# A change to a kernel

A Trainium2 kernel in raw Bass. Each change is traced through the code before it is run; then its result is given, and at the end why.

## The inputs

From the reference program:

~~~python
kernel_name = 'mk_adaln_ffn_d1_seqx_r4_8bed85'
~~~

The reference program's inputs, by name, type and shape:

~~~text
x: float32 [64, 64, 1024]
cond_128: float32 [64, 128]
fside_S_0: float32 [64]
L0_cond_weight: float32 [64, 16, 9]
L0_cond_c_weight: float32 [64, 128]
L0_ffn_gate: float32 [8, 16]
L0_ffn_kernel: float32 [1024, 1024]
L0_ffn_bias: float32 [1024]
L0_ffn_lora_A: float32 [16, 32, 1024]
L0_ffn_lora_B: float32 [16, 1024, 32]
L0_ffn_lora_A_shared: float32 [32, 1024]
L0_ffn_lora_B_shared: float32 [1024, 32]
~~~

## The kernel

This version passes the check below.

~~~python
import numpy as np
import concourse.bass as bass
from concourse import mybir
from contextlib import ExitStack
F32 = mybir.dt.float32
F32R = mybir.dt.float32r
ALU = mybir.AluOpType
ACT = mybir.ActivationFunctionType
AX = mybir.AxisListType
P = 128
NS, C, L = 64, 64, 1024
D = 1024
G, CG, TAPS = 4, 16, 9
CD = 128
NL, R = 16, 32
NB = 8
SB = NS // NB
J = 8
CL, CH = 4, 4
M = L // J
MB = M + 1
HALO = TAPS // 2
KC = 8
TT = SB * C // P
NG = SB * G
CHUNKS = 8
XSTART = [0, 16, 32, 48, 65, 81, 97, 113, MB]
XHALF = 528
XSTAGE = 17 * NG
CONVS = 2 * G
CBANKS = 3
R8 = 8
RQ = R // R8
STACK = 3 * R
POOL_X = (0, 2, 4, 6)
def adaln_ffn(nc, x, cond, cond_bias, conv_w, cond_w, gate, kern, bias,
              lora_a, lora_b, lora_as, lora_bs, out):
    b_scratch = nc.dram_tensor("b_scratch", [2, NB, R, D], F32, kind="Internal").ap()
    x_v = x.rearrange("n (g ch cl) l -> (n g) ch cl l", g=G, ch=CH)
    out_v = out.rearrange("n (g ch cl) l -> (n g) ch cl l", g=G, ch=CH)
    kern_v = kern.rearrange("(ma mm jh jl) d -> ma jh mm (jl d)", ma=4, mm=32, jh=4)
    la_v = lora_a.rearrange("n (r q) l -> (n r) q l", q=RQ)
    ctx = ExitStack()
    with ctx:
        def sb(name, shape, dt=F32):
            return ctx.enter_context(nc.sbuf_tensor(name, shape, dt))
        def ps(name, shape):
            return ctx.enter_context(nc.psum_tensor(name, shape, F32))
        def sem(name):
            return ctx.enter_context(nc.semaphore(name))
        def early(*specs):
            with ExitStack() as own:
                return [own.enter_context(nc.sbuf_tensor(*s)) for s in specs]
        la, lb = early(("la", [P, RQ, L], F32), ("lb", [P, NL, J, R], F32))
        lb_ord, be = early(("lb_ord", [P, J * RQ, NL, R8], F32), ("be", [P, RQ, D], F32R))
        w_hi = sb("w_hi", [P, KC, D], F32R)
        bs_rep, = early(("bs_rep", [P, J, 3, R], F32))
        w_raw, = early(("w_raw", [P, KC, D], F32))
        w_lo = sb("w_lo", [P, KC, D], F32R)
        la_lo, = early(("la_lo", [P, KC, RQ, P], F32R))
        y_hi = sb("y_hi", [P, KC * CL * CH, NG], F32R)
        y_lo = sb("y_lo", [P, KC * CL * CH, NG], F32R)
        x_hi = sb("x_hi", [P, G, MB, SB], F32R)
        x_lo = sb("x_lo", [P, G, MB, SB], F32R)
        x_in = sb("x_in", [P, CL, L + 2 * HALO])
        la_hi, = early(("la_hi", [P, KC, RQ, P], F32R))
        lbt, = early(("lbt", [P, RQ, D], F32))
        res = sb("res", [P, CL, D])
        t_hi = sb("t_hi", [P, 2, G, P], F32R)
        t_lo = sb("t_lo", [P, 2, G, P], F32R)
        x_stage = sb("x_stage", [P, 2, XSTAGE])
        cond_nat, cw_nat, cond_t, cw_rep, gmix_st = early(
            ("cond_nat", [NS, CD], F32), ("cw_nat", [C, CD], F32), ("cond_t", [CD, NS], F32),
            ("cw_rep", [P, G, P], F32), ("gmix_st", [P, 2, NB * R8], F32R))
        y_add = sb("y_add", [P, 2, 512])
        y_stage = sb("y_stage", [P, 2, 512])
        as_st, = early(("as_st", [P, L], F32R))
        bias_all = sb("bias_all", [P, D])
        a_eff = sb("a_eff", [P, NB, KC, R])
        taps, = early(("taps", [P, C, 2 * J], F32))
        b_cur = sb("b_cur", [P, D], F32R)
        as_rep, = early(("as_rep", [P, L], F32))
        ax_st = sb("ax_st", [P, 512], F32R)
        ax_sum = sb("ax_sum", [R, 512])
        bs_st, = early(("bs_st", [P, D], F32R))
        a_cur = sb("a_cur", [P, KC, 2, R], F32R)
        bs_nat = sb("bs_nat", [P, J, R])
        sb("bs_st_rest", [P, 256])
        ctx_all = sb("ctx_all", [P, G, NS])
        ident = sb("ident", [P, P])
        gate_nat = sb("gate_nat", [NB, NL])
        gate_rep = sb("gate_rep", [NB, NL, R8])
        diag = sb("diag", [P, R8])
        gmix = sb("gmix", [P, NB, R8])
        bias_nat = sb("bias_nat", [G, CG])
        bias_col = sb("bias_col", [P, G])
        bias_rep = sb("bias_rep", [G, P])
        main = [ps(f"main{i}", [P, D]) for i in range(2)]
        conv = [ps(f"conv{i}", [P, 512]) for i in range(CBANKS)]
        rank = ps("rank", [P, 512])
        taps_zero, halo_zero, ident_ready = sem("taps_zero"), sem("halo_zero"), sem("ident_ready")
        taps_in, ctx_in, bs_in, as_in = sem("taps_in"), sem("ctx_in"), sem("bs_in"), sem("as_in")
        gate_cp = sem("gate_cp")
        gate_in, la_in = sem("gate_in"), [sem(f"la_in{ma}") for ma in range(4)]
        lb_in = [sem(f"lb_in{h}") for h in range(2)]
        kern_in = [sem(f"kern_in{ma}") for ma in range(4)]
        gmix_hi, gmix_lo = sem("gmix_hi"), sem("gmix_lo")
        bias_in, cbias_in = sem("bias_in"), sem("cbias_in")
        thi_done, tlo_done = sem("thi_done"), sem("tlo_done")
        gate_tr, bias_rep_done, bcol_done = sem("gate_tr"), sem("bias_rep_done"), sem("bcol_done")
        ctx_tr, ctx_cp, ctx_mm, ctx_done = sem("ctx_tr"), sem("ctx_cp"), sem("ctx_mm"), sem("ctx_done")
        bs_cp, bs_tr, bs_hi, bs_lo = sem("bs_cp"), sem("bs_tr"), sem("bs_hi"), sem("bs_lo")
        as_hi, as_lo = sem("as_hi"), sem("as_lo")
        w_mm, w_sum, whi_done, wlo_done = sem("w_mm"), sem("w_sum"), sem("whi_done"), [sem(f"wlo_done{i}") for i in range(2)]
        diag_done, gmix_done = sem("diag_done"), sem("gmix_done")
        lahi_done, lalo_done, lb_ordered = sem("lahi_done"), sem("lalo_done"), sem("lb_ordered")
        a_mm, a_done = sem("a_mm"), sem("a_done")
        lb_tr, lbt_done, be_mm = sem("lb_tr"), sem("lbt_done"), sem("be_mm")
        be_hi, be_lo, be_out = sem("be_hi"), sem("be_lo"), sem("be_out")
        x_first = [sem(f"x_first{i}") for i in range(2)]
        x_loaded, xt_done, xhi_done, xlo_done = sem("x_loaded"), sem("xt_done"), sem("xhi_done"), sem("xlo_done")
        xlo_pool = sem("xlo_pool")
        conv_ready, conv_free, y_turned = sem("conv_ready"), sem("conv_free"), sem("y_turned")
        yhi_done, ylo_done = sem("yhi_done"), sem("ylo_done")
        ylo_own = sem("ylo_own")
        ahi_done, acur_done, b_loaded = sem("ahi_done"), sem("acur_done"), sem("b_loaded")
        ax_ready, ax_half, ax_summed = sem("ax_ready"), sem("ax_half"), sem("ax_summed")
        axhi_done, axlo_done = sem("axhi_done"), sem("axlo_done")
        tile_done, main_free = sem("tile_done"), sem("main_free")
        res_ready = sem("res_ready")
        stored = [sem(f"stored{c}") for c in range(TT)]
        block = ctx.enter_context(nc.Block())
        def y_part(y, mh, g):
            return y[:, mh * 64:(mh + 1) * 64, :].rearrange("p q (n g) -> p q n g", g=G)[:, :, :, g]
        def y_turn(i):
            return y_stage[:, i % 2, :].rearrange("p (q n) -> p q n", n=SB)
        def x_chunk(t, c):
            m0, m1 = XSTART[c], XSTART[c + 1]
            return t[:, :, m0:m1, :].rearrange("p g m n -> p m g n")
        def x_turn(c):
            m = XSTART[c + 1] - XSTART[c]
            return x_stage[:, c % 2, 0:m * NG].rearrange("p (m n g) -> p m g n", n=SB, g=G)
        def toeplitz(t, i):
            at = (J - 1 - i % J) * CG
            return t[:, i // J, :, at:at + CG].rearrange("p g (l h) -> p g l h", h=CH)
        def toeplitz_in(i):
            return taps[:, :, i].rearrange("p (g h l) -> p g l h", g=G, h=CH)
        def bs_cols(t, h):
            return t.rearrange("q (p j) -> q j p", j=J)[:, 4 * h:4 * h + 4, :]
        def bs_turned(t):
            return t.rearrange("q (j p) -> q j p", j=4)
        def a_out(k):
            return main[k // 4][:, (k % 4) * 256:(k % 4 + 1) * 256]
        def la_chunk(k):
            return (la[:, :, (k // 2) * 256:(k // 2 + 1) * 256]
                    .rearrange("p q (m h l) -> p q h m l", h=4, l=2)[:, :, :, :, k % 2])
        def la_turned(t, k):
            return t[:, k, :, :].rearrange("p q (h m) -> p q h m", h=4)
        def ordered(t, jl):
            return t.rearrange("p (q l h m) -> p q l h m", l=2, h=4, m=32)[:, :, jl]
        def natural(t, jl):
            return t.rearrange("p (q m h l) -> p q h m l", m=32, h=4, l=2)[:, :, :, :, jl]
        def lb_part(n4):
            ns = slice(4 * n4, 4 * n4 + 4)
            return (lb_ord[:, :, ns, :].rearrange("p (j q) n r -> p n j q r", q=RQ),
                    lb[:, ns, :, :].rearrange("p n j (r q) -> p n j q r", q=RQ))
        def w_bank(m):
            return rank if m < 8 else conv[(m - 8) % CBANKS]
        def y_split(b, i):
            if i % G == 3:
                return ylo_own, b * 2 + (i // G + 1)
            return ylo_done, b * (CONVS - 2) + (i + 1 - i // G)
        def x_split(b, c):
            if not isinstance(b, int):
                return xlo_done, (b - 1) * CHUNKS + (c + 1 + CHUNKS - len(POOL_X))
            if c in POOL_X:
                return xlo_pool, sum(1 for i in POOL_X if i <= c)
            return xlo_done, c + 1 - sum(1 for i in POOL_X if i <= c)
        def load_x(eng, b):
            for ch in range(CH):
                rows = x_v[bass.ds(b * NG, NG), ch, :, :]
                eng.dma_start(x_in[ch * NG:(ch + 1) * NG, :, HALO:HALO + L], rows).then_inc(x_loaded, 16)
        @block.sync
        def _(sp):
            sp.dma_start(gate_nat[:, :], gate).then_inc(gate_in, 16)
            for ma in range(4):
                cols = slice(ma * 256, (ma + 1) * 256)
                sp.dma_start(la[:, :, cols], la_v[:, :, cols]).then_inc(la_in[ma], 16)
                if ma == 1:
                    sp.dma_start(cond_nat[:, :], cond).then_inc(ctx_in, 16)
                    sp.dma_start(cw_nat[:, :], cond_w).then_inc(ctx_in, 16)
                    sp.dma_start(bs_nat[:, :, :], lora_bs.rearrange("(p j) r -> p j r", j=J)).then_inc(bs_in, 16)
                    sp.dma_start(bias_nat[:, :], cond_bias.rearrange("(g c) -> g c", g=G)).then_inc(cbias_in, 16)
            def load_first(half):
                at, end = ((0, XHALF), (XHALF, L))[half]
                for ch in range(CH):
                    sp.dma_start(x_in[ch * NG:(ch + 1) * NG, :, HALO + at:HALO + end],
                                 x_v[0:NG, ch, :, at:end]).then_inc(x_first[half], 16)
            load_first(0)
            sp.wait_ge(taps_zero, 1)
            for j in range(J):
                sp.dma_start(taps[j:P:J, :, J - 1 - j:J - 1 - j + TAPS],
                             conv_w.rearrange("o c k -> c o k")).then_inc(taps_in, 16)
            load_first(1)
            for h in range(2):
                ns = slice(8 * h, 8 * h + 8)
                sp.dma_start(lb[:, ns, :, :].rearrange("p n j r -> p n (j r)"),
                             lora_b[ns].rearrange("n (p j) r -> p n (j r)", j=J)).then_inc(lb_in[h], 16)
            for q in range(3):
                sp.dma_start(as_rep[q * R:(q + 1) * R, :], lora_as).then_inc(as_in, 16)
            sp.wait_ge(bs_tr, 1)
            for ma in range(4):
                for jh in range(4):
                    sp.dma_start(w_raw[jh * 32:(jh + 1) * 32, 2 * ma:2 * ma + 2, :].rearrange("m j d -> m (j d)"),
                                 kern_v[ma, jh]).then_inc(kern_in[ma], 16)
            for q in range(RQ):
                sp.wait_ge(be_hi, 2 * q + 2)
                sp.wait_ge(be_lo, 2 * q + 2)
                for h in range(2):
                    sp.dma_start(b_scratch[h].rearrange("b (r q) d -> (b r) q d", q=RQ)[:, q, :],
                                 be[h * 64:(h + 1) * 64, q, :].bitcast(F32)).then_inc(be_out, 16)
            sp.wait_ge(w_mm, 2 * KC)
            sp.dma_start(bias_all[:, :], bias.partition_broadcast(P)).then_inc(bias_in, 16)
            sp.wait_ge(be_out, 16 * 2 * RQ)
            def load_b(b):
                for q, part in enumerate((0, 1, 0)):
                    sp.dma_start(b_cur[q * R:(q + 1) * R, :].bitcast(F32).rearrange("r (a d) -> r a d", a=1),
                                 b_scratch[part, bass.ds(b, 1), :, :].rearrange("a r d -> r a d")).then_inc(b_loaded, 16)
            def store(b):
                for cl in range(TT):
                    sp.wait_ge(main_free, b * TT + (cl + 3))
                    for ch in range(CH):
                        sp.dma_start(out_v[bass.ds(b * NG, NG), ch, cl, :],
                                     res[ch * NG:(ch + 1) * NG, cl, :]).then_inc(stored[cl], 16)
            sp.wait_ge(tlo_done, 2 * J)
            load_b(0)
            sp.wait_ge(res_ready, TT)
            sp.wait_ge(xt_done, CHUNKS)
            load_x(sp, 1)
            store(0)
            with sp.Fori(1, NB - 1) as b:
                sp.wait_ge(tile_done, b * TT)
                load_b(b)
                sp.wait_ge(res_ready, b * TT + TT)
                sp.wait_ge(xt_done, b * CHUNKS + CHUNKS)
                load_x(sp, b + 1)
                store(b)
            sp.wait_ge(tile_done, (NB - 1) * TT)
            load_b(NB - 1)
            store(NB - 1)
            for cl in range(TT):
                sp.wait_ge(stored[cl], 16 * CH * NB)
        @block.gpsimd
        def _(pool):
            nc.gpsimd.memset(ident[:, :], 0.0).then_inc(ident_ready, 1)
            nc.gpsimd.memset(x_in[:, :, 0:HALO], 0.0).then_inc(halo_zero, 1)
            nc.gpsimd.memset(x_in[:, :, HALO + L:], 0.0).then_inc(halo_zero, 1)
            pool.wait_ge(ident_ready, 1)
            nc.gpsimd.affine_select(out=ident[:, :], in_=ident[:, :], compare_op=ALU.not_equal, fill=1.0,
                                    base=0, pattern=[[-1, P]], channel_multiplier=1).then_inc(ident_ready, 1)
            pool.wait_ge(bs_in, 16)
            nc.gpsimd.tensor_copy(bs_rep[:, :, :, :], bs_nat[:, :, :].unsqueeze(2).broadcast_to([P, J, 3, R])).then_inc(bs_cp, 1)
            for c in POOL_X:
                pool.wait_ge(xhi_done, c + 1)
                nc.gpsimd.tensor_tensor(x_chunk(x_lo, c), x_turn(c), x_chunk(x_hi, c).bitcast(F32),
                                        ALU.subtract).then_inc(xlo_pool, 1)
            def a_lo(b):
                pool.wait_ge(ahi_done, b + 1)
                nc.gpsimd.tensor_tensor(
                    a_cur[:, :, 1, :].rearrange("p (a k) r -> p a k r", a=1),
                    a_eff[:, bass.ds(b, 1), :, :],
                    a_cur[:, :, 0, :].bitcast(F32).rearrange("p (a k) r -> p a k r", a=1),
                    ALU.subtract).then_inc(acur_done, 1)
            def y_los(b):
                for i in range(CONVS):
                    mh, g = i // G, i % G
                    if g == 3:
                        continue
                    pool.wait_ge(yhi_done, b * CONVS + (i + 1))
                    nc.gpsimd.tensor_tensor(y_part(y_lo, mh, g), y_turn(i),
                                            y_part(y_hi, mh, g).bitcast(F32), ALU.subtract).then_inc(ylo_done, 1)
            def residual(cl):
                nc.gpsimd.tensor_tensor(res[:, cl, :], x_in[:, cl, HALO:HALO + L], bias_all[:, :],
                                        ALU.add).then_inc(res_ready, 1)
            y_los(0)
            for k in range(0, KC, 2):
                pool.wait_ge(whi_done, k + 1)
                nc.gpsimd.tensor_tensor(w_lo[:, k, :], w_raw[:, k, :], w_hi[:, k, :].bitcast(F32),
                                        ALU.subtract).then_inc(wlo_done[0], 1)
                if k == 4:
                    a_lo(0)
            pool.wait_ge(bias_in, 16)
            pool.wait_ge(be_mm, 2 * RQ)
            for cl in range(TT):
                residual(cl)
            with pool.Fori(1, NB) as b:
                a_lo(b)
                y_los(b)
                pool.wait_ge(x_loaded, b * 64)
                for cl in range(TT):
                    pool.wait_ge(stored[cl], b * 64)
                    residual(cl)
        @block.scalar
        def _(act):
            def xhi(b, c):
                if c == 0 and not isinstance(b, int):
                    act.wait_ge(conv_ready, b * CONVS)
                act.wait_ge(xt_done, b * CHUNKS + (c + 1))
                nc.scalar.activation(x_chunk(x_hi, c), x_turn(c), ACT.Copy).then_inc(xhi_done, 1)
            def yhi(b, i):
                act.wait_ge(y_turned, b * CONVS + (i + 1))
                nc.scalar.activation(y_part(y_hi, i // G, i % G), y_turn(i), ACT.Copy).then_inc(yhi_done, 1)
            def ahi(b):
                nc.scalar.activation(a_cur[:, :, 0, :].rearrange("p (a k) r -> p a k r", a=1),
                                     a_eff[:, bass.ds(b, 1), :, :], ACT.Copy).then_inc(ahi_done, 1)
            def ax_hi(b):
                act.wait_ge(ax_ready, b + 1)
                nc.scalar.activation(ax_sum[:, :], rank[R:2 * R, :], ACT.Copy).then_inc(ax_half, 1)
                act.wait_ge(ax_summed, b + 1)
                for q in range(2):
                    nc.scalar.activation(ax_st[q * R:(q + 1) * R, :], ax_sum[:, :], ACT.Copy).then_inc(axhi_done, 1)
            def whi(k):
                act.wait_ge(w_sum, 2 * k + 2)
                nc.scalar.activation(w_hi[:, k, :], w_raw[:, k, :], ACT.Copy).then_inc(whi_done, 1)
            act.wait_ge(gmix_done, 1)
            nc.scalar.activation(gmix_st[:, 0, :], gmix[:, :, :].rearrange("p b r -> p (b r)"), ACT.Copy).then_inc(gmix_hi, 1)
            for k in range(KC):
                if k % 2 == 0:
                    act.wait_ge(la_in[k // 2], 16)
                nc.scalar.activation(la_turned(la_hi, k), la_chunk(k), ACT.Copy).then_inc(lahi_done, 1)
            act.wait_ge(bs_tr, 1)
            for h in range(2):
                nc.scalar.activation(bs_cols(bs_st[0:STACK, :], h), bs_turned(conv[1 + h][0:STACK, :]),
                                     ACT.Copy).then_inc(bs_hi, 1)
            def t_his(i0, i1):
                for i in range(i0, i1):
                    nc.scalar.activation(toeplitz(t_hi, i), toeplitz_in(i), ACT.Copy).then_inc(thi_done, 1)
            def a_copies(k0, k1):
                for k in range(k0, k1):
                    act.wait_ge(a_mm, (k | 1) + 1)
                    nc.scalar.activation(a_eff[:, :, k, :].rearrange("p b (r q) -> p q b r", q=RQ),
                                         a_out(k).rearrange("p (q b r) -> p q b r", q=RQ, b=NB), ACT.Copy).then_inc(a_done, 1)
            xhi(0, 0)
            xhi(0, 1)
            act.wait_ge(taps_in, 16 * J)
            t_his(0, J)
            xhi(0, 2)
            xhi(0, 3)
            t_his(J, 2 * J)
            xhi(0, 4)
            xhi(0, 5)
            a_copies(0, 4)
            xhi(0, 6)
            yhi(0, 0)
            xhi(0, 7)
            yhi(0, 1)
            a_copies(4, KC)
            act.wait_ge(lalo_done, KC)
            for i in range(4):
                yhi(0, 2 + i)
                act.wait_ge(lb_in[i // 2], 16)
                dst, src = lb_part(i)
                nc.scalar.activation(dst, src, ACT.Copy).then_inc(lb_ordered, 1)
            act.wait_ge(as_in, 48)
            for jl in range(2):
                nc.scalar.activation(ordered(as_st[0:STACK, :], jl), natural(as_rep[0:STACK, :], jl),
                                     ACT.Copy).then_inc(as_hi, 1)
            def lb_copy(q):
                act.wait_ge(lb_tr, q + 1)
                nc.scalar.activation(lbt[:, q, :].rearrange("s (p j) -> s j p", j=J),
                                     main[q % 2][:, :].rearrange("s (j p) -> s j p", j=J), ACT.Copy).then_inc(lbt_done, 1)
            yhi(0, 6)
            lb_copy(0)
            yhi(0, 7)
            for q in range(1, RQ):
                lb_copy(q)
            for i in range(2 * RQ):
                act.wait_ge(be_mm, i + 1)
                nc.scalar.activation(be[0:64, i // 2, (i % 2) * 512:(i % 2 + 1) * 512],
                                     conv[i % CBANKS][0:NB * R8, :], ACT.Copy).then_inc(be_hi, 1)
                if i % 2 == 1 and i < 7:
                    whi(i // 2)
            whi(3)
            act.wait_ge(be_out, 16 * 2 * RQ)
            whi(4)
            whi(5)
            act.wait_ge(w_mm, 2 * KC)
            act.wait_ge(a_done, KC)
            ahi(0)
            whi(6)
            whi(7)
            ax_hi(0)
            with act.Fori(1, NB) as b:
                for c in range(CHUNKS):
                    xhi(b, c)
                act.wait_ge(ax_ready, b)
                ahi(b)
                act.wait_ge(tile_done, b * TT)
                for i in range(CONVS):
                    yhi(b, i)
                ax_hi(b)
        @block.vector
        def _(dve):
            dve.sem_inc(main_free, 2)
            dve.sem_inc(conv_free, CONVS)
            def xturn(b, c):
                if isinstance(b, int):
                    if c % 4 == 0:
                        dve.wait_ge(x_first[c // 4], 64)
                elif c == 0:
                    dve.wait_ge(x_loaded, b * 64)
                if c >= 2:
                    dve.wait_ge(*x_split(b, c - 2))
                elif not isinstance(b, int):
                    dve.wait_ge(*x_split(b, c - 2))
                m = XSTART[c + 1] - XSTART[c]
                blocks = x_in[:, :, :].rearrange("p c (m j) -> p m c j", j=J)[:, XSTART[c]:XSTART[c + 1]]
                nc.vector.transpose(x_stage[:, c % 2, 0:m * NG].rearrange("p (m s) -> p m s", s=NG),
                                    blocks).then_inc(xt_done, 1)
            def xlo(b, c):
                dve.wait_ge(xhi_done, b * CHUNKS + (c + 1))
                nc.vector.tensor_tensor(x_chunk(x_lo, c), x_turn(c), x_chunk(x_hi, c).bitcast(F32),
                                        ALU.subtract).then_inc(xlo_done, 1)
            def x_steps(b, c0, c1):
                for c in range(c0, c1):
                    xturn(b, c)
                    if c > c0:
                        xlo(b, c - 1)
                xlo(b, c1 - 1)
            def y_steps(b, between=()):
                def turn(i):
                    if i >= 2 or not isinstance(b, int):
                        dve.wait_ge(*(y_split(b, i - 2) if i >= 2 else y_split(b - 1, i - 2 + CONVS)))
                    dve.wait_ge(conv_free, b * CONVS + (i + 1 + CONVS))
                    src = y_add[:, i % 2, :].rearrange("p (a m n) -> p a n m", a=2, n=SB)
                    dst = y_stage[:, i % 2, :].rearrange("p (a q n) -> p a n q", a=2, n=SB)
                    nc.vector.transpose(dst, src).then_inc(y_turned, 1)
                def split(i):
                    dve.wait_ge(yhi_done, b * CONVS + (i + 1))
                    mh, g = i // G, i % G
                    nc.vector.tensor_tensor(y_part(y_lo, mh, g), y_turn(i), y_part(y_hi, mh, g).bitcast(F32),
                                            ALU.subtract).then_inc(ylo_own, 1)
                for i in range(CONVS):
                    g = i % G
                    dve.wait_ge(conv_ready, b * CONVS + (i + 1))
                    if i >= 2 or not isinstance(b, int):
                        dve.wait_ge(y_turned, b * CONVS + (i - 1))
                    term = ctx_all[:, g, bass.ds(b * SB, SB)].unsqueeze(1).broadcast_to([P, 64, SB])
                    nc.vector.tensor_tensor(y_add[:, i % 2, :].rearrange("p (m n) -> p m n", n=SB),
                                            conv[i % CBANKS][:, :].rearrange("p (m n) -> p m n", n=SB),
                                            term, ALU.add).then_inc(conv_free, 1)
                    if i >= 1:
                        turn(i - 1)
                    if i == G:
                        split(G - 1)
                    if i < len(between):
                        between[i]()
                turn(CONVS - 1)
                split(CONVS - 1)
            def ax_steps(b):
                dve.wait_ge(ax_half, b + 1)
                nc.vector.tensor_tensor(ax_sum[:, :], rank[0:R, :], ax_sum[:, :], ALU.add).then_inc(ax_summed, 1)
                dve.wait_ge(axhi_done, b * 2 + 2)
                nc.vector.tensor_tensor(ax_st[2 * R:STACK, :], ax_sum[:, :],
                                        ax_st[0:R, :].bitcast(F32), ALU.subtract).then_inc(axlo_done, 1)
            def finish(b, cl):
                dve.wait_ge(tile_done, b * TT + (cl + 1))
                dve.wait_ge(res_ready, b * TT + (cl + 1))
                nc.vector.tensor_tensor(res[:, cl, :], main[cl % 2][:, :], res[:, cl, :],
                                        ALU.add).then_inc(main_free, 1)
            nc.vector.memset(taps[:, :, :], 0.0).then_inc(taps_zero, 1)
            dve.wait_ge(ident_ready, 2)
            nc.vector.tensor_reduce(diag[:, :], ident[:, :].rearrange("p (n r) -> p r n", r=R8), AX.X, ALU.add).then_inc(diag_done, 1)
            dve.wait_ge(gate_in, 16)
            nc.vector.tensor_copy(gate_rep[:, :, :], gate_nat[:, :].unsqueeze(2).broadcast_to([NB, NL, R8])).then_inc(gate_cp, 1)
            dve.wait_ge(diag_done, 1)
            dve.wait_ge(gate_tr, 1)
            nc.vector.tensor_tensor(gmix[:, :, :], diag[:, :].unsqueeze(1).broadcast_to([P, NB, R8]),
                                    rank[:, P:P + NB].unsqueeze(2).broadcast_to([P, NB, R8]), ALU.mult).then_inc(gmix_done, 1)
            dve.wait_ge(gmix_hi, 1)
            nc.vector.tensor_tensor(gmix_st[:, 1, :], gmix[:, :, :].rearrange("p b r -> p (b r)"),
                                    gmix_st[:, 0, :].bitcast(F32), ALU.subtract).then_inc(gmix_lo, 1)
            def la_los(k0, k1):
                for k in range(k0, k1):
                    dve.wait_ge(lahi_done, k + 1)
                    nc.vector.tensor_tensor(la_turned(la_lo, k), la_chunk(k), la_turned(la_hi, k).bitcast(F32),
                                            ALU.subtract).then_inc(lalo_done, 1)
            dve.wait_ge(cbias_in, 16)
            nc.vector.tensor_copy(bias_rep[:, :].rearrange("g (j l h) -> g j l h", j=J, l=CL),
                                  bias_nat[:, :].rearrange("g (h l) -> g l h", l=CL)
                                  .unsqueeze(1).broadcast_to([G, J, CL, CH])).then_inc(bias_rep_done, 1)
            la_los(0, KC)
            dve.wait_ge(ctx_tr, 1)
            nc.vector.tensor_copy(cond_t[:, :], rank[:, 0:NS]).then_inc(ctx_cp, 1)
            for g in range(G):
                nc.vector.tensor_copy(
                    cw_rep[:, g, :].rearrange("p (j l h) -> p j l h", j=J, l=CL),
                    rank[:, NS + g * CG:NS + (g + 1) * CG].rearrange("p (h l) -> p l h", l=CL)
                    .unsqueeze(1).broadcast_to([P, J, CL, CH])).then_inc(ctx_cp, 1)
            dve.wait_ge(halo_zero, 2)
            xturn(0, 0)
            xturn(0, 1)
            dve.wait_ge(bs_hi, 2)
            for h in range(2):
                rows = slice(R, 2 * R)
                nc.vector.tensor_tensor(bs_cols(bs_st[rows, :], h), bs_turned(conv[1 + h][rows, :]),
                                        bs_cols(bs_st[rows, :], h).bitcast(F32), ALU.subtract).then_inc(bs_lo, 1)
            xlo(0, 1)
            dve.wait_ge(ctx_mm, 1)
            nc.vector.tensor_copy(bias_col[:, :], rank[:, P + NB:P + NB + G]).then_inc(bcol_done, 1)
            dve.wait_ge(bcol_done, 1)
            nc.vector.tensor_tensor(ctx_all[:, :, :], conv[0][:, 0:G * NS].rearrange("p (g n) -> p g n", g=G),
                                    bias_col[:, :].unsqueeze(2).broadcast_to([P, G, NS]), ALU.add).then_inc(ctx_done, 1)
            def t_los(i0, i1):
                for i in range(i0, i1):
                    dve.wait_ge(thi_done, i + 1)
                    nc.vector.tensor_tensor(toeplitz(t_lo, i), toeplitz_in(i), toeplitz(t_hi, i).bitcast(F32),
                                            ALU.subtract).then_inc(tlo_done, 1)
            xturn(0, 2)
            xturn(0, 3)
            t_los(0, J)
            xlo(0, 3)
            t_los(J, 2 * J)
            def xstep(c):
                xturn(0, c)
                if c % 2 == 0 and c > 4:
                    xlo(0, c - 1)
            xstep(4)
            xstep(5)
            y_steps(0, between=(lambda: xstep(6), lambda: xstep(7), lambda: xlo(0, 7)))
            for jl in range(2):
                dve.wait_ge(as_hi, jl + 1)
                nc.vector.tensor_tensor(ordered(as_st[2 * R:STACK, :], jl), natural(as_rep[2 * R:STACK, :], jl),
                                        ordered(as_st[2 * R:STACK, :], jl).bitcast(F32), ALU.subtract).then_inc(as_lo, 1)
            def w_lo_odd(k):
                dve.wait_ge(whi_done, k + 1)
                nc.vector.tensor_tensor(w_lo[:, k, :], w_raw[:, k, :], w_hi[:, k, :].bitcast(F32),
                                        ALU.subtract).then_inc(wlo_done[1], 1)
            def w_add(m):
                k, half = m // 2, slice((m % 2) * 512, (m % 2 + 1) * 512)
                dve.wait_ge(kern_in[k // 2], 64)
                dve.wait_ge(w_mm, m + 1)
                nc.vector.tensor_tensor(w_raw[:, k, half], w_bank(m)[:, :], w_raw[:, k, half], ALU.add).then_inc(w_sum, 1)
            for i in range(2 * RQ):
                w_add(i)
                dve.wait_ge(be_hi, i + 1)
                half = slice((i % 2) * 512, (i % 2 + 1) * 512)
                nc.vector.tensor_tensor(be[64:P, i // 2, half], conv[i % CBANKS][0:NB * R8, :],
                                        be[0:64, i // 2, half].bitcast(F32), ALU.subtract).then_inc(be_lo, 1)
                if i == 5:
                    w_lo_odd(1)
            for m in range(8, 12):
                w_add(m)
            w_lo_odd(3)
            for m in range(12, 16):
                w_add(m)
            w_lo_odd(5)
            w_lo_odd(7)
            ax_steps(0)
            with dve.Fori(1, NB) as b:
                finish(b - 1, 0)
                x_steps(b, 0, 3)
                finish(b - 1, 1)
                x_steps(b, 3, 6)
                finish(b - 1, 2)
                x_steps(b, 6, CHUNKS)
                finish(b - 1, 3)
                y_steps(b)
                ax_steps(b)
            for cl in range(TT):
                finish(NB - 1, cl)
        @block.tensor
        def _(pe):
            mm = nc.tensor.matmul
            pe.wait_ge(ident_ready, 2)
            pe.wait_ge(gate_cp, 1)
            mm(rank[:, P:P + NB], gate_rep[:, :, :].rearrange("b n r -> b (n r)"), ident[0:NB, 0:NB],
               start=True, stop=True).then_inc(gate_tr, 1)
            def mix_a(k):
                pe.wait_ge(lalo_done, k + 1)
                for q in range(RQ):
                    for a, part in ((la_hi, 0), (la_hi, 1), (la_lo, 0)):
                        last = mm(a_out(k)[:, q * 64:(q + 1) * 64], a[:, k, q, :], gmix_st[:, part, :],
                                  start=a is la_hi and part == 0, stop=a is la_lo)
                last.then_inc(a_mm, 1)
            pe.wait_ge(gmix_lo, 1)
            for k in range(4):
                mix_a(k)
            pe.wait_ge(ctx_in, 32)
            nc.tensor.transpose(rank[:, 0:NS], cond_nat[:, :], ident[0:NS, 0:NS])
            nc.tensor.transpose(rank[:, NS:NS + C], cw_nat[:, :], ident[0:C, 0:C])
            pe.wait_ge(bias_rep_done, 1)
            nc.tensor.transpose(rank[:, P + NB:P + NB + G], bias_rep[:, :], ident[0:G, 0:G]).then_inc(ctx_tr, 1)
            mix_a(4)
            pe.wait_ge(bs_cp, 1)
            for j in range(J):
                last = nc.tensor.transpose(conv[1 + j // 4][0:STACK, (j % 4) * P:(j % 4 + 1) * P],
                                           bs_rep[:, j, :, :].rearrange("p a r -> p (a r)"), ident[:, :])
            last.then_inc(bs_tr, 1)
            mix_a(5)
            pe.wait_ge(ctx_cp, 1 + G)
            for g in range(G):
                last = mm(conv[0][:, g * NS:(g + 1) * NS], cw_rep[:, g, :], cond_t[:, :], start=True, stop=True)
            last.then_inc(ctx_mm, 1)
            mix_a(6)
            mix_a(7)
            def convolve(b, between={}):
                for i in range(CONVS):
                    mh, g = i // G, i % G
                    if isinstance(b, int) and b == 0:
                        if g == 0:
                            pe.wait_ge(*x_split(0, 4 * mh + 2))
                            pe.wait_ge(*x_split(0, 4 * mh + 3))
                    elif i == 0:
                        pe.wait_ge(xlo_done, b * CHUNKS + (CHUNKS - len(POOL_X)))
                    before = i - CBANKS if i >= CBANKS else (6, 7, 5)[i] - CONVS
                    pe.wait_ge(conv_free, b * CONVS + (before + 1 + CONVS))
                    n = 0
                    for w in range(2):
                        rows = slice(mh * 64 + w, mh * 64 + w + 64)
                        for lhs, rhs in ((t_hi, x_hi), (t_hi, x_lo), (t_lo, x_hi)):
                            last = mm(conv[i % CBANKS][:, :], lhs[:, w, g, :],
                                      rhs[:, g, rows, :].rearrange("p m n -> p (m n)"), start=n == 0, stop=n == 5)
                            n += 1
                    last.then_inc(conv_ready, 1)
                    if i in between:
                        between[i]()
            def turn_b(q):
                if q == 0:
                    pe.wait_ge(lb_ordered, 4)
                if q < 2:
                    pe.wait_ge(a_done, KC)
                else:
                    pe.wait_ge(lbt_done, q - 1)
                for j in range(J):
                    t = nc.tensor.transpose(main[q % 2][:, j * P:(j + 1) * P],
                                            lb_ord[:, j * RQ + q, :, :].rearrange("p n r -> p (n r)"), ident[:, :])
                t.then_inc(lb_tr, 1)
            def mix_b(i):
                pe.wait_ge(lbt_done, i // 2 + 1)
                if i < CBANKS:
                    pe.wait_ge(conv_free, 2 * CONVS)
                else:
                    pe.wait_ge(be_lo, i - CBANKS + 1)
                mm(conv[i % CBANKS][0:NB * R8, :], gmix[:, :, :].rearrange("p b r -> p (b r)"),
                   lbt[:, i // 2, (i % 2) * 512:(i % 2 + 1) * 512], start=True, stop=True).then_inc(be_mm, 1)
            def merge(m):
                if 1 <= m < 8:
                    pe.wait_ge(w_sum, m)
                elif 8 <= m < 8 + CBANKS:
                    pe.wait_ge(be_lo, 2 * RQ)
                elif m >= 8 + CBANKS:
                    pe.wait_ge(w_sum, m - CBANKS + 1)
                mm(w_bank(m)[:, :], as_st[0:STACK, (m // 2) * P:(m // 2 + 1) * P],
                   bs_st[0:STACK, (m % 2) * 512:(m % 2 + 1) * 512], start=True, stop=True).then_inc(w_mm, 1)
            pe.wait_ge(tlo_done, 2 * J)
            pe.wait_ge(ctx_done, 1)
            pe.wait_ge(bs_lo, 2)
            convolve(0, between={6: lambda: turn_b(0), 7: lambda: turn_b(1)})
            turn_b(2)
            turn_b(3)
            pe.wait_ge(as_lo, 2)
            for i in range(2 * RQ):
                mix_b(i)
                merge(i)
            def dense(b, cl, k):
                yh = y_hi[:, (k * CL + cl) * CH:(k * CL + cl + 1) * CH, :].rearrange("p h s -> p (h s)")
                yl = y_lo[:, (k * CL + cl) * CH:(k * CL + cl + 1) * CH, :].rearrange("p h s -> p (h s)")
                for lhs, rhs, first in ((yh, w_hi, True), (yh, w_lo, False), (yl, w_hi, False)):
                    for h in range(2):
                        mm(main[cl % 2][:, h * 512:(h + 1) * 512], lhs, rhs[:, k, h * 512:(h + 1) * 512],
                           start=k == 0 and first, stop=False)
            def lowrank(b, cl):
                for h in range(2):
                    last = mm(main[cl % 2][:, h * 512:(h + 1) * 512], ax_st[0:STACK, cl * P:(cl + 1) * P],
                              b_cur[0:STACK, h * 512:(h + 1) * 512], start=False, stop=True)
                last.then_inc(tile_done, 1)
            def with_a(b):
                pe.wait_ge(acur_done, b + 1)
                for kk in range(KC):
                    lhs = a_cur[:, kk, :, :].rearrange("p a r -> p (a r)")
                    for y in (y_hi, y_lo):
                        last = mm(rank[0:2 * R, :], lhs, y[:, kk * 16:(kk + 1) * 16, :].rearrange("p q s -> p (q s)"),
                                  start=kk == 0 and y is y_hi, stop=kk == KC - 1 and y is y_lo)
                last.then_inc(ax_ready, 1)
            def tokens(b):
                first = isinstance(b, int) and b == 0
                pe.wait_ge(*y_split(b, 2))
                pe.wait_ge(*y_split(b, 3))
                pe.wait_ge(main_free, b * TT + 2)
                for k in range(4):
                    if first:
                        for m in ((8, 9, 10), (11, 12, 13), (14, 15), ())[k]:
                            merge(m)
                        pe.wait_ge(wlo_done[k % 2], k // 2 + 1)
                    dense(b, 0, k)
                    dense(b, 1, k)
                pe.wait_ge(*y_split(b, 6))
                pe.wait_ge(*y_split(b, 7))
                with_a(b)
                for cl in range(2):
                    for k in range(4, KC):
                        if first and cl == 0:
                            pe.wait_ge(wlo_done[k % 2], k // 2 + 1)
                        dense(b, cl, k)
                    if cl == 0:
                        pe.wait_ge(axlo_done, b + 1)
                        pe.wait_ge(b_loaded, b * 48 + 48)
                    lowrank(b, cl)
                for cl in range(2, TT):
                    pe.wait_ge(main_free, b * TT + (cl + 1))
                    for k in range(KC):
                        dense(b, cl, k)
                    lowrank(b, cl)
            pe.wait_ge(lbt_done, RQ)
            tokens(0)
            convolve(1)
            with pe.Fori(1, NB - 1) as b:
                tokens(b)
                convolve(b + 1)
            tokens(NB - 1)
_INS = ['x', 'cond_128', 'fside_S_0', 'L0_cond_weight', 'L0_cond_c_weight', 'L0_ffn_gate', 'L0_ffn_kernel',
        'L0_ffn_bias', 'L0_ffn_lora_A', 'L0_ffn_lora_B', 'L0_ffn_lora_A_shared', 'L0_ffn_lora_B_shared']
def kernel(**inputs):
    import concourse.bacc as bacc
    from concourse.bass_utils import run_bass_kernel_spmd
    nc = bacc.Bacc("TRN2", target_bir_lowering=False, num_devices=1)
    arrays, args = {}, []
    for name in _INS:
        a = np.ascontiguousarray(inputs[name])
        arrays[f"in_{name}"] = a
        args.append(nc.dram_tensor(f"in_{name}", a.shape, mybir.dt.from_np(a.dtype), kind="ExternalInput").ap())
    args.append(nc.dram_tensor("out", (NS, C, L), F32, kind="ExternalOutput").ap())
    adaln_ffn(nc, *args)
    r = run_bass_kernel_spmd(nc, [arrays], core_ids=[0])
    return r.results[0]["out"]
~~~

## The check

Each version is built for the chip and then run in the instruction-level simulator with its race detector on. The run must end, and the outputs must be finite and agree with the reference within bounds. A version can fail by a data race, a semaphore race, a deadlock, NaN or inf, wrong values, a read of memory that it has not written, or a refusal by the build. The simulator fills memory that was never written with NaN and refuses most reads of bytes that still belong to an earlier tile. The race detector takes semaphore waits and drains, with what follows from them, as order. Queue order serves between TensorE's matmuls and transposes, except in the row-tile case below; on another engine it does not order a compute instruction's write after an earlier compute instruction's read, whatever the distance. It also counts as data races, when nothing orders them, two engines on one PSUM bank and 32-partition quadrant, reads included; two matmuls from different row tiles of one tiling mode into one bank and quadrant; and two Pool instructions in which different Q7 cores both read or both write the same 16 partitions, the cores being counted from each operand's start partition. A wait on an engine's compute instruction covers its earlier compute instructions. Most reads of SBUF or PSUM bytes last written under another tensor's name are refused, padding included.

## Change 1, to the kernel above

~~~diff
--- before.py
+++ after.py
@@ -57,21 +57,20 @@
         bs_rep, = early(("bs_rep", [P, J, 3, R], F32))
         w_raw, = early(("w_raw", [P, KC, D], F32))
         w_lo = sb("w_lo", [P, KC, D], F32R)
-        la_lo, = early(("la_lo", [P, KC, RQ, P], F32R))
         y_hi = sb("y_hi", [P, KC * CL * CH, NG], F32R)
         y_lo = sb("y_lo", [P, KC * CL * CH, NG], F32R)
         x_hi = sb("x_hi", [P, G, MB, SB], F32R)
         x_lo = sb("x_lo", [P, G, MB, SB], F32R)
         x_in = sb("x_in", [P, CL, L + 2 * HALO])
-        la_hi, = early(("la_hi", [P, KC, RQ, P], F32R))
+        la_ord, = early(("la_ord", [P, KC, RQ, P], F32))
         lbt, = early(("lbt", [P, RQ, D], F32))
         res = sb("res", [P, CL, D])
         t_hi = sb("t_hi", [P, 2, G, P], F32R)
         t_lo = sb("t_lo", [P, 2, G, P], F32R)
         x_stage = sb("x_stage", [P, 2, XSTAGE])
-        cond_nat, cw_nat, cond_t, cw_rep, gmix_st = early(
+        cond_nat, cw_nat, cond_t, cw_rep = early(
             ("cond_nat", [NS, CD], F32), ("cw_nat", [C, CD], F32), ("cond_t", [CD, NS], F32),
-            ("cw_rep", [P, G, P], F32), ("gmix_st", [P, 2, NB * R8], F32R))
+            ("cw_rep", [P, G, P], F32))
         y_add = sb("y_add", [P, 2, 512])
         y_stage = sb("y_stage", [P, 2, 512])
         as_st, = early(("as_st", [P, L], F32R))
@@ -104,7 +103,6 @@
         gate_in, la_in = sem("gate_in"), [sem(f"la_in{ma}") for ma in range(4)]
         lb_in = [sem(f"lb_in{h}") for h in range(2)]
         kern_in = [sem(f"kern_in{ma}") for ma in range(4)]
-        gmix_hi, gmix_lo = sem("gmix_hi"), sem("gmix_lo")
         bias_in, cbias_in = sem("bias_in"), sem("cbias_in")
         thi_done, tlo_done = sem("thi_done"), sem("tlo_done")
         gate_tr, bias_rep_done, bcol_done = sem("gate_tr"), sem("bias_rep_done"), sem("bcol_done")
@@ -113,7 +111,7 @@
         as_hi, as_lo = sem("as_hi"), sem("as_lo")
         w_mm, w_sum, whi_done, wlo_done = sem("w_mm"), sem("w_sum"), sem("whi_done"), [sem(f"wlo_done{i}") for i in range(2)]
         diag_done, gmix_done = sem("diag_done"), sem("gmix_done")
-        lahi_done, lalo_done, lb_ordered = sem("lahi_done"), sem("lalo_done"), sem("lb_ordered")
+        la_ordered, lb_ordered = sem("la_ordered"), sem("lb_ordered")
         a_mm, a_done = sem("a_mm"), sem("a_done")
         lb_tr, lbt_done, be_mm = sem("lb_tr"), sem("lbt_done"), sem("be_mm")
         be_hi, be_lo, be_out = sem("be_hi"), sem("be_lo"), sem("be_out")
@@ -165,7 +163,9 @@
             return (lb_ord[:, :, ns, :].rearrange("p (j q) n r -> p n j q r", q=RQ),
                     lb[:, ns, :, :].rearrange("p n j (r q) -> p n j q r", q=RQ))
         def w_bank(m):
-            return rank if m < 8 else conv[(m - 8) % CBANKS]
+            if m < 8:
+                return main[m % 4 // 2][:, (m % 2) * 512:(m % 2 + 1) * 512]
+            return (rank, *conv)[m % 4][:, :]
         def y_split(b, i):
             if i % G == 3:
                 return ylo_own, b * 2 + (i // G + 1)
@@ -322,12 +322,10 @@
             def whi(k):
                 act.wait_ge(w_sum, 2 * k + 2)
                 nc.scalar.activation(w_hi[:, k, :], w_raw[:, k, :], ACT.Copy).then_inc(whi_done, 1)
-            act.wait_ge(gmix_done, 1)
-            nc.scalar.activation(gmix_st[:, 0, :], gmix[:, :, :].rearrange("p b r -> p (b r)"), ACT.Copy).then_inc(gmix_hi, 1)
             for k in range(KC):
                 if k % 2 == 0:
                     act.wait_ge(la_in[k // 2], 16)
-                nc.scalar.activation(la_turned(la_hi, k), la_chunk(k), ACT.Copy).then_inc(lahi_done, 1)
+                nc.scalar.activation(la_turned(la_ord, k), la_chunk(k), ACT.Copy).then_inc(la_ordered, 1)
             act.wait_ge(bs_tr, 1)
             for h in range(2):
                 nc.scalar.activation(bs_cols(bs_st[0:STACK, :], h), bs_turned(conv[1 + h][0:STACK, :]),
@@ -355,12 +353,17 @@
             xhi(0, 7)
             yhi(0, 1)
             a_copies(4, KC)
-            act.wait_ge(lalo_done, KC)
-            for i in range(4):
-                yhi(0, 2 + i)
+            def lb_part_copy(i):
                 act.wait_ge(lb_in[i // 2], 16)
                 dst, src = lb_part(i)
                 nc.scalar.activation(dst, src, ACT.Copy).then_inc(lb_ordered, 1)
+            yhi(0, 2)
+            lb_part_copy(0)
+            yhi(0, 3)
+            lb_part_copy(1)
+            lb_part_copy(2)
+            yhi(0, 4)
+            lb_part_copy(3)
             act.wait_ge(as_in, 48)
             for jl in range(2):
                 nc.scalar.activation(ordered(as_st[0:STACK, :], jl), natural(as_rep[0:STACK, :], jl),
@@ -369,17 +372,18 @@
                 act.wait_ge(lb_tr, q + 1)
                 nc.scalar.activation(lbt[:, q, :].rearrange("s (p j) -> s j p", j=J),
                                      main[q % 2][:, :].rearrange("s (j p) -> s j p", j=J), ACT.Copy).then_inc(lbt_done, 1)
-            yhi(0, 6)
-            lb_copy(0)
-            yhi(0, 7)
-            for q in range(1, RQ):
+            yhi(0, 5)
+            for q in range(2):
                 lb_copy(q)
+                yhi(0, 6 + q)
+            lb_copy(2)
+            lb_copy(3)
             for i in range(2 * RQ):
                 act.wait_ge(be_mm, i + 1)
                 nc.scalar.activation(be[0:64, i // 2, (i % 2) * 512:(i % 2 + 1) * 512],
                                      conv[i % CBANKS][0:NB * R8, :], ACT.Copy).then_inc(be_hi, 1)
-                if i % 2 == 1 and i < 7:
-                    whi(i // 2)
+                if i in (2, 4, 6):
+                    whi(i // 2 - 1)
             whi(3)
             act.wait_ge(be_out, 16 * 2 * RQ)
             whi(4)
@@ -477,19 +481,10 @@
             dve.wait_ge(gate_tr, 1)
             nc.vector.tensor_tensor(gmix[:, :, :], diag[:, :].unsqueeze(1).broadcast_to([P, NB, R8]),
                                     rank[:, P:P + NB].unsqueeze(2).broadcast_to([P, NB, R8]), ALU.mult).then_inc(gmix_done, 1)
-            dve.wait_ge(gmix_hi, 1)
-            nc.vector.tensor_tensor(gmix_st[:, 1, :], gmix[:, :, :].rearrange("p b r -> p (b r)"),
-                                    gmix_st[:, 0, :].bitcast(F32), ALU.subtract).then_inc(gmix_lo, 1)
-            def la_los(k0, k1):
-                for k in range(k0, k1):
-                    dve.wait_ge(lahi_done, k + 1)
-                    nc.vector.tensor_tensor(la_turned(la_lo, k), la_chunk(k), la_turned(la_hi, k).bitcast(F32),
-                                            ALU.subtract).then_inc(lalo_done, 1)
             dve.wait_ge(cbias_in, 16)
             nc.vector.tensor_copy(bias_rep[:, :].rearrange("g (j l h) -> g j l h", j=J, l=CL),
                                   bias_nat[:, :].rearrange("g (h l) -> g l h", l=CL)
                                   .unsqueeze(1).broadcast_to([G, J, CL, CH])).then_inc(bias_rep_done, 1)
-            la_los(0, KC)
             dve.wait_ge(ctx_tr, 1)
             nc.vector.tensor_copy(cond_t[:, :], rank[:, 0:NS]).then_inc(ctx_cp, 1)
             for g in range(G):
@@ -540,15 +535,17 @@
                 k, half = m // 2, slice((m % 2) * 512, (m % 2 + 1) * 512)
                 dve.wait_ge(kern_in[k // 2], 64)
                 dve.wait_ge(w_mm, m + 1)
-                nc.vector.tensor_tensor(w_raw[:, k, half], w_bank(m)[:, :], w_raw[:, k, half], ALU.add).then_inc(w_sum, 1)
+                nc.vector.tensor_tensor(w_raw[:, k, half], w_bank(m), w_raw[:, k, half], ALU.add).then_inc(w_sum, 1)
             for i in range(2 * RQ):
-                w_add(i)
+                if i >= 1:
+                    w_add(i - 1)
                 dve.wait_ge(be_hi, i + 1)
                 half = slice((i % 2) * 512, (i % 2 + 1) * 512)
                 nc.vector.tensor_tensor(be[64:P, i // 2, half], conv[i % CBANKS][0:NB * R8, :],
                                         be[0:64, i // 2, half].bitcast(F32), ALU.subtract).then_inc(be_lo, 1)
-                if i == 5:
+                if i == 6:
                     w_lo_odd(1)
+            w_add(7)
             for m in range(8, 12):
                 w_add(m)
             w_lo_odd(3)
@@ -577,13 +574,12 @@
             mm(rank[:, P:P + NB], gate_rep[:, :, :].rearrange("b n r -> b (n r)"), ident[0:NB, 0:NB],
                start=True, stop=True).then_inc(gate_tr, 1)
             def mix_a(k):
-                pe.wait_ge(lalo_done, k + 1)
+                pe.wait_ge(la_ordered, k + 1)
                 for q in range(RQ):
-                    for a, part in ((la_hi, 0), (la_hi, 1), (la_lo, 0)):
-                        last = mm(a_out(k)[:, q * 64:(q + 1) * 64], a[:, k, q, :], gmix_st[:, part, :],
-                                  start=a is la_hi and part == 0, stop=a is la_lo)
+                    last = mm(a_out(k)[:, q * 64:(q + 1) * 64], la_ord[:, k, q, :],
+                              gmix[:, :, :].rearrange("p b r -> p (b r)"), start=True, stop=True)
                 last.then_inc(a_mm, 1)
-            pe.wait_ge(gmix_lo, 1)
+            pe.wait_ge(gmix_done, 1)
             for k in range(4):
                 mix_a(k)
             pe.wait_ge(ctx_in, 32)
@@ -645,24 +641,26 @@
                 mm(conv[i % CBANKS][0:NB * R8, :], gmix[:, :, :].rearrange("p b r -> p (b r)"),
                    lbt[:, i // 2, (i % 2) * 512:(i % 2 + 1) * 512], start=True, stop=True).then_inc(be_mm, 1)
             def merge(m):
-                if 1 <= m < 8:
-                    pe.wait_ge(w_sum, m)
-                elif 8 <= m < 8 + CBANKS:
+                if m < 4:
+                    pe.wait_ge(lbt_done, RQ)
+                elif m < 8 or m >= 12:
+                    pe.wait_ge(w_sum, m - 3)
+                elif m > 8:
                     pe.wait_ge(be_lo, 2 * RQ)
-                elif m >= 8 + CBANKS:
-                    pe.wait_ge(w_sum, m - CBANKS + 1)
-                mm(w_bank(m)[:, :], as_st[0:STACK, (m // 2) * P:(m // 2 + 1) * P],
+                mm(w_bank(m), as_st[0:STACK, (m // 2) * P:(m // 2 + 1) * P],
                    bs_st[0:STACK, (m % 2) * 512:(m % 2 + 1) * 512], start=True, stop=True).then_inc(w_mm, 1)
             pe.wait_ge(tlo_done, 2 * J)
             pe.wait_ge(ctx_done, 1)
             pe.wait_ge(bs_lo, 2)
-            convolve(0, between={6: lambda: turn_b(0), 7: lambda: turn_b(1)})
+            convolve(0, between={5: lambda: turn_b(0), 6: lambda: turn_b(1)})
             turn_b(2)
             turn_b(3)
             pe.wait_ge(as_lo, 2)
             for i in range(2 * RQ):
                 mix_b(i)
-                merge(i)
+                if i >= 1:
+                    merge(i - 1)
+            merge(7)
             def dense(b, cl, k):
                 yh = y_hi[:, (k * CL + cl) * CH:(k * CL + cl + 1) * CH, :].rearrange("p h s -> p (h s)")
                 yl = y_lo[:, (k * CL + cl) * CH:(k * CL + cl + 1) * CH, :].rearrange("p h s -> p (h s)")
@@ -690,13 +688,15 @@
                 pe.wait_ge(main_free, b * TT + 2)
                 for k in range(4):
                     if first:
-                        for m in ((8, 9, 10), (11, 12, 13), (14, 15), ())[k]:
+                        for m in ((8,), (9, 10, 11), (12, 13), (14, 15))[k]:
                             merge(m)
                         pe.wait_ge(wlo_done[k % 2], k // 2 + 1)
                     dense(b, 0, k)
                     dense(b, 1, k)
                 pe.wait_ge(*y_split(b, 6))
                 pe.wait_ge(*y_split(b, 7))
+                if first:
+                    pe.wait_ge(w_sum, 2 * KC)
                 with_a(b)
                 for cl in range(2):
                     for k in range(4, KC):
@@ -712,7 +712,7 @@
                     for k in range(KC):
                         dense(b, cl, k)
                     lowrank(b, cl)
-            pe.wait_ge(lbt_done, RQ)
+            pe.wait_ge(w_sum, 8)
             tokens(0)
             convolve(1)
             with pe.Fori(1, NB - 1) as b:
~~~

### Trace

1. Hunks in order.
- Allocation: `la_lo`, `la_hi` and `gmix_st` go; `la_ord` (F32, 8·4·128·4 = 16 KiB) stands in `la_hi`'s place.
- Semaphores: `gmix_hi/gmix_lo` and `lahi_done/lalo_done` go; `la_ordered` comes.
- `w_bank`: m<8 uses the four `main` banks, m≥8 uses `rank, conv0..2`.
- ACT: one fp32 copy of la; `lb_part_copy` and `yhi` reordered; `whi` moved to i = 2, 4, 6.
- DVE: `gmix_st` low part and `la_los` removed; `w_add` lags by one.
- PE: one fp32 matmul per `mix_a` quarter; `merge` waits, `turn_b` positions, lagged merges, merge groups in `tokens`, waits on `w_sum`.

2. Layout. `early` tensors are freed at once, so persistent addresses do not move. From 0: la 0–16 KiB, lb 16–32; lb_ord 0–16, be 16–32; w_hi 0–32; w_raw and w_lo 32–64; y_hi at 64. `la_lo` had lain under y_hi, which now has no earlier owner. `la_ord` lies under lbt or res as `la_hi` did. The cond group shrinks to 512+512+256+2048 = 3328 bytes, inside y_add's 4 KiB. Nothing grows.

3. Does `lb_ord` overwrite la too early, now that `act.wait_ge(lalo_done, KC)` is gone? la's only readers are ACT's eight copies; queue order alone would not order the write after them. Before `lb_part_copy(0)`, `a_copies(4, KC)` waits `a_mm` ≥ 8, posted by `mix_a(7)` after PE's `la_ordered` ≥ 8. The copies are complete by then, and DVE no longer reads la.

4. Does lbt overwrite `la_ord` while it is read? `lb_copy(0)` waits `lb_tr` ≥ 1, a PE increment after all `mix_a` matmuls; a wait covers PE's earlier instructions. `res` is written only after `be_mm` ≥ 8. lbt is fully written by `lb_copy` under its own name before `mix_b` reads it.

5. New operands of `mix_a`: stationary `la_ord[:, k, q, :]` is 128×128 F32, moving `gmix` is 128×64 F32, output fp32 in PSUM. The same dtype pair serves `mix_b`. Each matmul has start and stop, so no open group can be cleared by another in its bank. `pe.wait_ge(gmix_done, 1)` orders gmix and also DVE's read of `rank[:, P:P+NB]` before the transposes write rank. `a_copies` waits `(k|1)+1`, so both k of a bank are done before ACT reads it. fp32 values replace a split sum, so precision does not fall.

6. Waits lost on DVE: `gmix_hi` and `lahi_done` ordered only the removed operations. The following `cond_t` copy has `ctx_tr`; `xturn(0,0)` has `x_first` and `halo_zero`. On ACT the lost `gmix_done` guarded only `gmix_st`.

7. Does `turn_b(0)` after convolution 5 deadlock? It needs `lb_ordered` ≥ 4, hence `yhi(0,4)` before `lb_part_copy(3)`. That needs `y_turned` 5, given by `turn(4)` in DVE's i=5 trip, which needs `conv_ready` 6: convolution 5, already issued. turn(4) needs the Pool split of y2, whose `yhi(0,2)` precedes the first lb copy. Closed. `yhi(0,5)` needs convolution 6, after turn_b(0), whose lb copies ACT has done. `yhi(0,6)` needs convolution 7, after `turn_b(1)`, which waits only `a_done`. turn_b(2) and (3) need lbt_done 1 and 2; ACT reaches lb_copy(1) after yhi(0,6), which needs no turn_b(2).

8. Merge banks: m=0..3 take main0 low/high, main1 low/high; 4..7 repeat them. m<4 wait `lbt_done` ≥ 4, so ACT has finished reading main; `a_done` had been waited before. m=4 waits `w_sum` 1, m=7 waits 4: the add of m−4 has read the same bank. Each half is one exact 2 KiB bank, so DVE reading one and PE writing another do not collide.

9. Run the loop. PE: mix_b(0); mix_b(1), merge(0); ...; mix_b(5) waits be_lo 3, then merge(4) waits w_sum 1; mix_b(7) waits be_lo 5; merge(6) w_sum 3; merge(7) w_sum 4. DVE at i=0 gives be_lo 1; at i does w_add(i−1), needing merge(i−1), which follows mix_b(i), needing be_lo i−2. At i=5: w_add(4) needs w_mm 5, after mix_b(5) and be_lo 3, already given. Last: w_add(7) after be_lo 8. No cycle.

10. ACT in that loop: after be_hi 3, whi(0) needs w_sum 2, given in DVE's i=2 trip before its be_hi 3 wait. After be_hi 5, whi(1) needs w_sum 4, i=4 trip. After be_hi 7, whi(2) needs w_sum 6, i=6 trip. `w_lo_odd(1)` at i=6 needs whi_done 2, given at ACT i=4. whi(3) needs w_sum 8, from w_add(7). whi(0) overwrites lb_ord only after w_sum, which follows PE's turns; whi(4) still waits `be_out`.

11. merge(8) has no wait on rank: is that a bank conflict? Rank's last use before it is DVE's `bias_col` copy, and `ctx_done`, a later DVE instruction, was waited by PE before convolve(0). Merges no longer used rank for m<8. Closed. m=9..11 take conv0..2 and wait be_lo 8; DVE had waited each be_hi, so ACT's reads are done too. m=12 waits w_sum 9 (rank read), m=15 waits 12 (conv2 read).

12. Entry to tokens(0): `w_sum` ≥ 8 shows DVE has read every main bank before dense starts. k=1 needs w_lo_odd(1), which is done before w_add(8). k=2's merges need w_sum 9 and 10, from merges 8 and 9 already issued. k=3 issues 14 and 15 after w_sum 11 and 12, then needs w_lo_odd(3), queued after w_add(11); whi(3) is available. Then w_sum 16 needs merges 12..15, all issued. `ahi(0)` gets w_mm 16, so `acur_done` follows. whi(6) needs w_sum 14 and whi(7) 16; both are met.

13. Reuse after that: `with_a` writes rank after w_sum 16, covering w_add(12). convolve(1) reuses conv0..2 after the same wait. Later batches have no changed lines. Each changed semaphore has one incrementing engine: la_ordered ACT, w_sum DVE, w_mm PE.

14. No fault stands. The riskiest access is lb_ord over la on one ACT queue, closed by `a_mm` ≥ 8; next is merge into main, closed by `lbt_done` ≥ RQ. The forecast is that the version passes.

Verdict before the run: it passes the check (chance of passing: 90 in 100).

### Result

The version passed the check.

## Why change 1 passed

A near version failed with a data race:

~~~text
PsumBankConflict: PSUM bank conflict (core 0): PE WRITE(rank) and the earlier DVE READ(rank) both use PSUM bank 7, partitions 0-31, and nothing orders them: the earlier instruction is DVE instruction #85 and engine PE is only synchronized with DVE instructions through #84.
Prior Instruction I-835 : DVE TensorTensor wait:S[w_mm]>=13 out=[dt.float32@w_raw_set+6144:[[8192, 128], [1, 512]]] in=[dt.float32@rank_set:[[512, 128], [1, 512]], dt.float32@w_raw_set+6144:[[8192, 128], [1, 512]]] op=AluOpType.add  update:S[w_sum]++1
[cut]
~~~

From that version to this one:

~~~diff
--- before.py
+++ after.py
@@ -696,4 +696,6 @@
                 pe.wait_ge(*y_split(b, 6))
                 pe.wait_ge(*y_split(b, 7))
+                if first:
+                    pe.wait_ge(w_sum, 2 * KC)
                 with_a(b)
                 for cl in range(2):
~~~

The tightest place is `rank`. Change 1 moves merges 8 and 12 into it (`(rank, *conv)[m % 4]`). `w_add(12)` then reads `rank` on DVE shortly before `with_a(0)` writes it from PE.

`with_a`'s own wait does not cover that read. `acur_done` leads back to `ahi(0)`, which waits `w_mm`, a count of matmuls, not of DVE reads. The line that closes it is `pe.wait_ge(w_sum, 2 * KC)`: the sixteenth add is a later DVE instruction than `w_add(12)`.

The near version lacks only that line. Its message names a DVE add that waits `S[w_mm]>=13`, which is `w_add(12)`, reading `rank` in bank 7, and a PE write to `rank`. DVE #84, the last one PE was synchronized with, is likely `w_lo_odd(3)`, through `wlo_done[1]` ≥ 2 at k = 3; it stands directly before `w_add(12)`.

In the kernel before the change, `rank` served merges 0 to 7. `merge(8)`'s wait for `be_lo` 8 came after `w_add(7)`, so `with_a` was safe.

The deciding rule is in the check and the message, and the Trainium skill's PSUM page agrees: two engines on one bank and quadrant must be ordered by semaphore.

The trace in hindsight. The forecast was right. Step 13 decided it: "with_a writes rank after w_sum 16, covering w_add(12)", which is exactly the pair that the near version's message reports. Step 12 shows that the same wait cannot hang, since merges 12 to 15 are issued before it.

The counts were recounted: 3328 bytes, `be_lo` 3 and 5, `w_sum` 9 to 12, 14 and 16.

Step 14 ranks `lb_ord` over `la` as the riskiest access; the near version shows `rank` at `with_a` hung on a single line.

The pass settles for the simulator the open doubts on the fp32 `mix_a` operands and their precision in step 5, and on the reordered `turn_b` in step 7. A chip run is not run.

To carry over. When a change moves scratch matmul results into another PSUM bank, find the next TensorE write to that bank and check that its waits count the other engine's last read, not merely the matmuls that fed it.
